# A change to a kernel

A Trainium2 kernel in raw Bass. Each change is traced through the code before it is run; then its result is given, and at the end why.

## The inputs

From the reference program:

~~~python
kernel_name = 'mk_seq_postln_d1_jaxref_r4_360aa1'
_drawn_inputs = setup_inputs
def setup_inputs(seed: int=0):
    np.random.seed(seed)
    _w = jnp.asarray
    def _L0_attn_setup():
        import math
        import jax, jax.numpy as jnp
        import numpy as np
        EPS_SUM = 1e-07
        EPS_NORM = 1e-12
        def _l2norm(x, axis):
            n = jnp.sqrt(jnp.sum(x * x, axis=axis, keepdims=True))
            return x / jnp.maximum(n, EPS_NORM)
        key = jax.random.key(seed)
        ks = jax.random.split(key, 5)
        b, N, C = (4, 1024, 256)
        x = jax.random.normal(ks[0], (b, N, C), dtype=jnp.float32)
        Wqkv = jax.random.normal(ks[1], (C, 3 * C), dtype=jnp.float32) / math.sqrt(C)
        bqkv = jax.random.normal(ks[2], (3 * C,), dtype=jnp.float32) * 0.01
        Wln = jax.random.normal(ks[3], (C, C), dtype=jnp.float32) / math.sqrt(C)
        bln = jax.random.normal(ks[4], (C,), dtype=jnp.float32) * 0.01
        return {'x': x, 'Wqkv': Wqkv, 'bqkv': bqkv, 'Wln': Wln, 'bln': bln}
    _L0_attn_in = _L0_attn_setup()
    def _L0_ffn_setup():
        import jax, jax.numpy as jnp
        import numpy as np
        B, S, D = (4, 1024, 256)
        E, H = (16, 128)
        key = jax.random.key(seed)
        k0, k1, k2, k3 = jax.random.split(key, 4)
        std = 1.0 / np.sqrt(D)
        input_tensor = jax.random.normal(k0, (B, S, D), dtype=jnp.float32)
        expert_sel = jax.random.normal(k1, (E, D), dtype=jnp.float32) * std
        keys = jax.random.normal(k2, (E, D, H), dtype=jnp.float32) * std
        values = jax.random.normal(k3, (E, H, D), dtype=jnp.float32) * (1.0 / np.sqrt(E * H))
        return {'input_tensor': input_tensor, 'expert_sel': expert_sel, 'keys': keys, 'values': values}
    _L0_ffn_in = _L0_ffn_setup()
    _d = {'L0_attn_x': _L0_attn_in['x'], 'L0_attn_Wqkv': _L0_attn_in['Wqkv'], 'L0_attn_bqkv': _L0_attn_in['bqkv'], 'L0_attn_Wln': _L0_attn_in['Wln'], 'L0_attn_bln': _L0_attn_in['bln'], 'L0_ffn_expert_sel': _L0_ffn_in['expert_sel'], 'L0_ffn_keys': _L0_ffn_in['keys'], 'L0_ffn_values': _L0_ffn_in['values']}
    _x0 = _d['L0_attn_x']
    _d['L0_attn_x'] = jax.random.normal(jax.random.fold_in(jax.random.key(seed), 1), (8, 1024, 256), dtype=_x0.dtype)
    del _x0
    return _d
def setup_inputs(seed=0):
    import zlib
    import numpy as np
    out = dict(_drawn_inputs(seed))
    spreads = {}
    factors = {'L0_attn_bln': 8.0}
    for name, (base, spread) in spreads.items():
        noise = np.random.default_rng([zlib.crc32(name.encode()), seed]).standard_normal(out[name].shape)
        drawn = base * np.exp(spread * noise) if base else spread * noise
        out[name] = jnp.asarray(drawn.astype(out[name].dtype))
    for name, factor in factors.items():
        out[name] = (out[name] * factor).astype(out[name].dtype)
    return out
~~~

## The kernel

This version passes the check below. Parts that the changes do not touch are left out, as marked.

~~~python
from contextlib import ExitStack
import concourse.bass as bass
from concourse import mybir
F32 = mybir.dt.float32
F32R = mybir.dt.float32r
ALU = mybir.AluOpType
ACT = mybir.ActivationFunctionType
AX_X = mybir.AxisListType.X
P = 128
B, N, C = 8, 1024, 256
E, H = 16, 128
M = C // P
T = N // P
GT = 4
GN = GT * P
G = T // GT
STEPS = G * E
LAG = 1
LOW = 32
EPS_SUM = 1e-7
EPS_NORM = 1e-12
EPS_LN = 1e-5
LIFT = 2.0 ** 20
WPIECES = 8
WPIECE = 2 * M * E * H // WPIECES
LOOP = dict(
    plan={
        0: [("QT", 2)], 1: [("ZA", 0), ("ZA", 1), ("QT", 3)], 2: [("ZN", 0), ("Y", 4)], 3: [("ZN", 1)], 4: [("Y", 5)],
        5: [("Y", 6), ("XT", 4)], 6: [("Y", 7), ("XT", 5)], 7: [("XT", 6), ("QK", 0)],
        8: [("XT", 7), ("QK", 1)], 9: [("GG", 0)], 10: [("QK", 2), ("GG", 1), ("LG", 1)], 11: [("QK", 3)],
        12: [("GG", 2), ("QK", 4)], 13: [("GG", 3)], 14: [("QK", 5)], 15: [("GG", 4), ("QK", 6)],
        16: [("GG", 5)], 17: [("ZA", 0), ("ZA", 1), ("QK", 7)], 18: [("GG", 6)], 19: [("KS", 0), ("ZN", 0), ("GG", 7)],
        20: [("ZN", 1)], 21: [("KV", 0), ("QT", 0)], 22: [("QT", 1)], 23: [("Y", 0)],
        24: [("Y", 1), ("XT", 0)], 25: [("Y", 2), ("XT", 1)], 26: [("Y", 3)], 27: [("XT", 2), ("XT", 3)],
        29: [("LG", 0)],
    },
    split_xT={4: 0, 9: 1}, split_x={5: 0, 10: 1, 13: 2, 16: 3},
# ... lines 38 to 40 left out
FIRST = dict(
# ... lines 42 to 52 left out
LAST = dict(plan={1: [("ZA", 0), ("ZA", 1), ("ZN", 0), ("ZN", 1)]}, split_xT={}, split_x={}, bias_x={}, scale_q={},
            gpsimd_xT=(), gpsimd_x=())
LAST_STEPS = 3
RING_KINDS = ("QT", "Y", "XT", "LG", "KS", "KV")
FIRST_STEP = min(FIRST["split_xT"])
SETUP_STEPS = (5, 8, 9, 10)
SIGMOID_STEP = 20
PIECE_STEPS = ((-1, 9), (-1, 17), (-1, 20), (0, 0), (0, 2), (0, 3), (0, 5), (0, 7))
PIECE_LO_STEPS = ((-1, 10), (-1, 18), (-1, 21), (0, 1), (0, 3), (0, 4), (0, 6), (0, 8))
PIECE_LOADS = ((-1, 11), (-1, 19), (-1, 24), (0, 1), (0, 3), (0, 4))
def batch_offset(kind, a):
    if kind in ("Y", "XT"):
        return int(a < GT)
    if kind == "QT":
        return int(a < T // 4)
    if kind == "LG":
        return 1 - a
    return 1
def schedule(it):
    if isinstance(it, int) and (it < 0 or it == B):
        return FIRST if it < 0 else LAST
    return LOOP
def stages(it, s):
    out = []
    for kind, a in schedule(it)["plan"].get(s, ()):
        if kind in ("ZA", "ZN"):
            g = 0 if s >= E else -1
            if 0 <= G * it + g < G * B:
                out.append((kind, a, g))
        elif 0 <= it + batch_offset(kind, a) < B:
            out.append((kind, a, batch_offset(kind, a)))
    return out
def ring_uses():
    return [(it, s, kind, a, off) for it in range(-1, B + 1) for s in range(STEPS)
            if not (it < 0 and s < FIRST_STEP) for kind, a, off in stages(it, s) if kind in RING_KINDS]
RING = ring_uses()
RING_AT = {u[:4]: n for n, u in enumerate(RING)}
def build_program(nc, x, xT, wqk, wvT, wln, b_qk, b_v, b_ln, esel, keys, values, ident_in, out):
    with ExitStack() as ctx:
        def sb(name, shape, dt=F32):
            return ctx.enter_context(nc.sbuf_tensor(name, shape, dt))
        def bank(name):
            return ctx.enter_context(nc.psum_tensor(name, [P, 512], F32))
        def sem(name):
            return ctx.enter_context(nc.semaphore(name))
# ... lines 98 to 106 left out
        ones = sb("ones", [P, P])
        eps_ln = sb("eps_ln", [P, 1])
        x_raw = sb("x_raw", [P, T, C])
        xT_raw = sb("xT_raw", [P, M, GN])
        xT_h, xT_l = sb("xT_h", [P, G, M, GN], F32R), sb("xT_l", [P, G, M, GN], F32R)
        x_h, x_l = sb("x_h", [P, 2, C], F32R), sb("x_l", [P, 2, C], F32R)
        qk = sb("qk", [P, 2 * C])
# ... lines 114 to 120 left out
        k2_total, k4_total = sb("k2_total", [P, C]), sb("k4_total", [P, C])
        col_sums = sb("col_sums", [P, 4, 2])
        col_norm, col_scale = sb("col_norm", [P, M, 2]), sb("col_scale", [P, M, 2])
        gT_h, gT_l = k2_h, k2_l
        kvw_h, kvw_l = sb("kvw_h", [P, M, C], F32R), sb("kvw_l", [P, M, C], F32R)
        qT_h, qT_l = sb("qT_h", [P, 2, 2, M, P], F32R), sb("qT_l", [P, 2, 2, M, P], F32R)
        y = sb("y", [P, 2, C])
        y_stats, y_mv = sb("y_stats", [P, 2, 6]), sb("y_mv", [P, 2, 2])
        y_std, y_rstd = sb("y_std", [P, 2]), sb("y_rstd", [P, 2])
        kvw = y
        x1 = sb("x1", [P, T, C])
        x1T_h, x1T_l = sb("x1T_h", [P, G, M, GN], F32R), sb("x1T_l", [P, G, M, GN], F32R)
        sel = sb("sel", [E, GN])
        sel_rows = sb("sel_rows", [P, E // 4, GN])
        sel_all = sb("sel_all", [P, 2, GN])
        gated = sb("gated", [P, GN])
        gated_h, gated_l = sb("gated_h", [P, 2, GN], F32R), sb("gated_l", [P, 2, GN], F32R)
        w_room = sb("w_room", [P, WPIECE])
        z = sb("z", [P, 2, 2, C])
        z_stats, z_mv = sb("z_stats", [P, 2, 2, 6]), sb("z_mv", [P, 2, 2, 2])
        z_std, z_rstd, z_shift = (sb(n, [P, 2, 2]) for n in ("z_std", "z_rstd", "z_shift"))
        w_stage = [w_room[:], z[:].rearrange("p a t c -> p (a t c)")]
        wqk_raw = x1[:, 0:4, :].rearrange("p (m a) c -> p m a c", m=M)
        wvT_raw, wln_raw = x1[:, 4:6, :], x1[:, 6:8, :]
        wqk_flat = wqk_raw.rearrange("p m a c -> p (m a) c")
        wqk_hi_flat = wqk_h[:].rearrange("p m (a c) -> p (m a) c", a=2)
        wqk_lo_flat = wqk_l[:].rearrange("p m (a c) -> p (m a) c", a=2)
        minus_mean, bias_mean = sb("minus_mean", [P, 2 * M]), sb("bias_mean", [P, 2])
        bqk_raw = sel_all[:, 0].rearrange("p (a c) -> p a c", a=2)
        bln_raw = y[:, 1]
        bv_col = sb("bv_col", [P, M])
        bv_wide = y[:, 0].rearrange("p (m n) -> p m n", m=M)
        table_ahead = sb("table_ahead", [P, 2])
        esel_raw = sb("esel_raw", [P, M, E])
        up_bank = [bank("up_bank0"), bank("up_bank1")]
        down_bank = [bank("down_bank0"), bank("down_bank1")]
        qk_bank, g_bank = bank("qk_bank"), bank("g_bank")
        ring_bank = [bank("ring_bank0"), bank("ring_bank1")]
        (w_qk_in, w_v_in, w_ln_in, bias_in, small_in) = map(sem, (
            "w_qk_in", "w_v_in", "w_ln_in", "bias_in", "small_in"))
        piece_in = [sem("piece_in0"), sem("piece_in1")]
        piece_hi, piece_lo = sem("piece_hi"), sem("piece_lo")
        (constants_set, wqk_summed, wqk_mean_set, wqk_hi, wqk_lo, bias_summed, bias_mean_set, qk_bias_set,
         bv_spread, wvl_made, wvl_hi, wvl_lo, esel_hi, esel_lo, bvl_made, bvl_copied, out_bias_set) = map(sem, (
             "constants_set", "wqk_summed", "wqk_mean_set", "wqk_hi", "wqk_lo", "bias_summed",
             "bias_mean_set", "qk_bias_set", "bv_spread", "wvl_made", "wvl_hi", "wvl_lo", "esel_hi",
             "esel_lo", "bvl_made", "bvl_copied", "out_bias_set"))
        x_in, xT_in = [sem("x_in0"), sem("x_in1")], sem("xT_in")
        xT_hi, xT_lo = sem("xT_hi"), sem("xT_lo")
        x_hi, x_lo, x_biased = map(sem, ("x_hi", "x_lo", "x_biased"))
        (qk_projected, qk_biased, q_squared, k_squared, q_fourth, k_eps, k_scaled, k_hi, k_fourth, k_lo,
         k_summed, k4_summed, g_added) = map(sem, (
             "qk_projected", "qk_biased", "q_squared", "k_squared", "q_fourth", "k_eps", "k_scaled",
             "k_hi", "k_fourth", "k_lo", "k_summed", "k4_summed", "g_added"))
        (q_lifted, q_rooted, q_floored, q_max, q_scale_set, g_hi, g_lo, cols_summed, cols_copied,
         cols_rooted, cols_inverted, kv_projected, cols_scaled) = map(sem, (
             "q_lifted", "q_rooted", "q_floored", "q_max", "q_scale_set", "g_hi", "g_lo", "cols_summed",
             "cols_copied", "cols_rooted", "cols_inverted", "kv_projected", "cols_scaled"))
        kv_summed, kv_hi, kv_lo = map(sem, ("kv_summed", "kv_hi", "kv_lo"))
        q_scaled = sem("q_scaled")
        q_transposed, qT_hi, qT_lo = map(sem, ("q_transposed", "qT_hi", "qT_lo"))
        (y_projected, y_added, y_stated, y_aggregated, y_rooted, y_inverted, x1_made, x1_transposed,
         x1T_hi, x1T_lo) = map(sem, (
             "y_projected", "y_added", "y_stated", "y_aggregated", "y_rooted", "y_inverted", "x1_made",
             "x1_transposed", "x1T_hi", "x1T_lo"))
        logits_made, logits_low, logits_summed, sel_made = map(sem, (
            "logits_made", "logits_low", "logits_summed", "sel_made"))
        rows_in = [sem("rows_in%d" % j) for j in range(4)]
        sel_spread, up_made, gate_applied, gated_hi, gated_lo, down_made = map(sem, (
            "sel_spread", "up_made", "gate_applied", "gated_hi", "gated_lo", "down_made"))
        last_out_made = sem("last_out_made")
        last_half_made = sem("last_half_made")
        (z_added, z_stated, z_aggregated, z_rooted, z_inverted, z_shift_made, out_made) = map(sem, (
            "z_added", "z_stated", "z_aggregated", "z_rooted", "z_inverted",
            "z_shift_made", "out_made"))
        stored = [sem("stored0"), sem("stored1")]
        stood = sem("stood")
        spread_ready = sem("spread_ready")
        def tile(b, t):
            return b * T + (t + 1)
        def pair(b, p):
            return b * (T // 2) + (p + 1)
        def half(b, h):
            return b * G + (h + 1)
        def out_pair(it, goff, p):
            return it * (2 * G) + (goff * 2 + p + 1)
        def at_least(eng, sm, count):
            if not isinstance(count, int) or count > 0:
                eng.wait_ge(sm, count)
        def stand_at(eng, sm, count):
            at_least(eng, sm, count)
            if not isinstance(count, int):
                eng.sem_inc(stood, 1)
        def ring_place(it, s, kind, a):
            rep = it if isinstance(it, int) else 1
            n = RING_AT[(rep, s, kind, a)]
            if n < 2:
                return ring_bank[n % 2], None, 0
            pit, ps, pkind, pa, poff = RING[n - 2]
            b = it + (pit - rep) + poff
            read = {"QT": lambda: (qT_lo, pair(b, pa)), "Y": lambda: (y_added, tile(b, pa)),
                    "XT": lambda: (x1T_lo, tile(b, pa)), "LG": lambda: (logits_summed, half(b, pa)),
                    "KS": lambda: (cols_copied, b + 1), "KV": lambda: (kv_summed, b * M + M)}[pkind]()
            return (ring_bank[n % 2],) + read
        def ring_of(it, s, kind, a):
            rep = it if isinstance(it, int) else 1
            return ring_bank[RING_AT[(rep, s, kind, a)] % 2]
        def planned(it, s, kinds):
            return [(k, a, off) for k, a, off in stages(it if isinstance(it, int) else 1, s) if k in kinds]
        def transposed_first(planned_stages):
            return sorted(planned_stages, key=lambda stage: stage[0] != "XT")
        def has(it, off, lo=0):
            return not isinstance(it, int) or lo <= it + off < B
        def run(eng, step):
            for s in range(FIRST_STEP, STEPS):
                step(-1, s)
            for s in range(STEPS):
                step(0, s)
            for it in range(1, B):
                for s in range(STEPS):
                    step(it, s)
            for s in range(LAST_STEPS):
                step(B, s)
        def it_is(it, s, first):
            return isinstance(it, int) and it < 0 and s == first
        def first_iteration(it):
            return isinstance(it, int) and it < 0
        def qk_bank_of(it, t):
            return up_bank[1] if first_iteration(it) and t % 2 else qk_bank
        def qk_of(it, t):
            return gated if first_iteration(it) and t % 2 else qk
        def x_h_of(it, i):
            return gated_h[:, :, 0:C] if first_iteration(it) and i % 2 else x_h[:]
        def x_l_of(it, i):
            return gated_l[:, :, 0:C] if first_iteration(it) and i % 2 else x_l[:]
        def last_iteration(it):
            return isinstance(it, int) and it == B
        def step_exists(it, s, lag=0):
            return not isinstance(it, int) or 0 <= it * STEPS + s - lag < B * STEPS
        def step_no(it, s, lag=0):
            return it * STEPS + (s - lag)
# ... lines 262 to 265 left out
        def piece(i, part):
            flat = (keys_flat, vals_flat)[i % 2]
            return flat[part][:, (i // 2) * WPIECE:(i // 2 + 1) * WPIECE]
        def first_group(it, g):
            return isinstance(it, int) and it == 0 and g == 0
        block = ctx.enter_context(nc.Block())
        @block.sync
        def _(sp):
            def load_half(it, h):
                at_least(sp, xT_lo, half(it + 1, h) - 1)
                sp.dma_start(xT_raw[:], xT[it + 1, :, h]).then_inc(xT_in, 16)
                at_least(sp, y_added, tile(it, GT * h + GT - 1))
                sp.dma_start(x_raw[:, GT * h:GT * h + GT],
                             x_dram[it + 1, :, GT * h:GT * h + GT]).then_inc(x_in[h], 16)
            def load_piece(i):
                src = (keys, values)[i % 2]
                sp.dma_start(w_stage[i % 2], src[:, (i // 2) * WPIECE:(i // 2 + 1) * WPIECE]
                             ).then_inc(piece_in[i % 2], 16)
            def store_pair(it, goff, p):
                if last_iteration(it):
                    sp.wait_ge(out_made, 2 * out_pair(it, goff, -1) + p + 1)
                    sp.wait_ge(last_out_made, p + 1)
                else:
                    at_least(sp, out_made, 2 * out_pair(it, goff, p))
                g = goff % G
                b = it + (goff - g) // G
                t = GT * g + 2 * p
                sp.dma_start(out_dram[b, :, t:t + 2], z[:, p]).then_inc(stored[p], 16)
            def move_rows(it, off, g):
                stand_at(sp, sel_made, half(it + off, g))
                at_least(sp, sel_spread, (it + off) * STEPS + g * E)
                for j in (1, 2, 3, 0):
                    sp.dma_start(sel_rows[0:P:32, j], sel[j:E:4, :]).then_inc(rows_in[j], 16)
            sp.dma_start(wqk_raw, wqk).then_inc(w_qk_in, 16)
            sp.dma_start(xT_raw[:], xT[0, :, 0]).then_inc(xT_in, 16)
            sp.dma_start(bqk_raw, b_qk.partition_broadcast(P)).then_inc(bias_in, 16)
            sp.dma_start(x_raw[:, 0:GT], x_dram[0, :, 0:GT]).then_inc(x_in[0], 16)
            sp.dma_start(wvT_raw, wvT).then_inc(w_v_in, 16)
            sp.dma_start(wln_raw, wln).then_inc(w_ln_in, 16)
            for dst, src in ((bln_raw, b_ln.partition_broadcast(P)), (bv_col[:], b_v), (esel_raw[:], esel),
                             (ident[:], ident_in)):
                sp.dma_start(dst, src).then_inc(small_in, 16)
            load_half(-1, 1)
            for i in range(2):
                load_piece(i)
            def step(it, s):
                if isinstance(it, int) and (it, s) in PIECE_LOADS:
                    i = 2 + PIECE_LOADS.index((it, s))
                    sp.wait_ge(piece_lo, i - 1)
                    load_piece(i)
                if s == 0 and has(it, 1):
                    load_half(it, 0)
                if s == 7 and has(it, 1) and not (isinstance(it, int) and it < 0):
                    load_half(it, 1)
                for kind, a, off in planned(it, s, ("LG", "ZN")):
                    if kind == "LG":
                        move_rows(it, off, a)
                    else:
                        store_pair(it, off, a)
            run(sp, step)
            for p in range(2):
                sp.wait_ge(stored[p], 16 * G * B)
        @block.gpsimd
        def _(pool):
            nc.gpsimd.memset(ones[:], 1.0).then_inc(constants_set, 1)
            nc.gpsimd.memset(eps_ln[:], EPS_LN).then_inc(constants_set, 1)
            nc.gpsimd.memset(esel_h[:].bitcast(F32), 0.0).then_inc(constants_set, 1)
            nc.gpsimd.memset(esel_hl[:].bitcast(F32), 0.0).then_inc(constants_set, 1)
            for s in range(FIRST_STEP, STEPS):
                if FIRST["split_x"].get(s - 1) in FIRST["gpsimd_x"]:
                    i = FIRST["split_x"][s - 1]
                    pool.wait_ge(x_hi, i + 1)
                    nc.gpsimd.tensor_tensor(x_l_of(-1, i), x_raw[:, 2 * i:2 * i + 2], x_h_of(-1, i).bitcast(F32),
                                            ALU.subtract).then_inc(x_lo, 1)
                if FIRST["split_xT"].get(s - 1) in FIRST["gpsimd_xT"]:
                    h = FIRST["split_xT"][s - 1]
                    pool.wait_ge(xT_hi, h + 1)
                    nc.gpsimd.tensor_tensor(xT_l[:, h], xT_raw[:], xT_h[:, h].bitcast(F32),
                                            ALU.subtract).then_inc(xT_lo, 1)
                for kind, t, off in planned(-1, s - 1, ("QK",)):
                    if t > 0:
                        pool.wait_ge(k_fourth, tile(0, t))
                        pool.wait_ge(k4_summed, tile(0, t - 1))
                        nc.gpsimd.tensor_tensor(k4_total[:], k4_total[:], k4[:], ALU.add).then_inc(k4_summed, 1)
            def spread_group(grp):
                for e in range(E):
                    stand_at(pool, gate_applied, grp * E + (e - 1))
                    i, j = divmod(e, 4)
                    if e == 0:
                        stand_at(pool, sel_made, grp + 1)
                        row = sel[0:1, :]
                    else:
                        if e <= 4:
                            stand_at(pool, rows_in[j], grp * 16 + 16)
                        row = sel_rows[32 * i:32 * i + 1, j]
                    nc.gpsimd.partition_broadcast(sel_all[:, e % 2], row, P).then_inc(sel_spread, 1)
            pool.wait_ge(qk_bias_set, 2)
            nc.gpsimd.partition_broadcast(sel_all[:, 1, 0:P], ones[0:1, :], P).then_inc(spread_ready, 1)
            pool.wait_ge(spread_ready, 1)
            spread_group(0)
            for grp in range(1, B * G):
                spread_group(grp)
        @block.scalar
        def _(act):
            def copy(dst, src, **kw):
                return nc.scalar.activation(dst, src, ACT.Copy, **kw)
            def wqk_split_hi():
                act.wait_ge(wqk_mean_set, 1)
                for i in range(2 * M):
                    nc.scalar.activation(wqk_hi_flat[:, i], wqk_flat[:, i], ACT.Identity,
                                         bias=minus_mean[:, i:i + 1]).then_inc(wqk_hi, 1)
            def wvl_esel_hi():
                act.wait_ge(wvl_made, 1)
                copy(wvl_h[:].rearrange("p m c -> p (m c)"), down_bank[0][:]).then_inc(wvl_hi, 1)
                act.wait_ge(constants_set, 4)
                act.wait_ge(small_in, 64)
                copy(esel_hl[:, :, 0:E], esel_raw[:])
                copy(esel_h[:, :, 0:E], esel_raw[:]).then_inc(esel_hi, 1)
            def weights_hi(i):
                act.wait_ge(piece_in[i % 2], 16 * (i // 2 + 1))
                copy(piece(i, 0), w_stage[i % 2]).then_inc(piece_hi, 1)
            def split_hi(it, s):
                sch = schedule(it)
                if s in sch["split_xT"] and has(it, 1):
                    h = sch["split_xT"][s]
                    at_least(act, xT_in, (it + 1) * (16 * G) + 16 * (h + 1))
                    at_least(act, y_projected, tile(it, GT * h + GT - 1))
                    copy(xT_h[:, h], xT_raw[:]).then_inc(xT_hi, 1)
                if s in sch["split_x"] and has(it, 1):
                    i = sch["split_x"][s]
                    at_least(act, x_in[i // 2], (it + 1) * 16 + 16)
                    at_least(act, g_added, tile(it + 1, 2 * i - (3 if first_iteration(it) else 1)))
                    copy(x_h_of(it, i), x_raw[:, 2 * i:2 * i + 2]).then_inc(x_hi, 1)
            def squares(it, b, t):
                n = tile(b, t)
# ... lines 401 to 412 left out
            def k_normalised_hi(b, t):
                n = tile(b, t)
                act.wait_ge(k_scaled, n)
                at_least(act, g_added, n - 2)
                at_least(act, kv_projected, b)
                copy(k2_h[:, t % 2], k2[:, t % 2], scale=k_scale[:, t % 2:t % 2 + 1]).then_inc(k_hi, 1)
                at_least(act, k4_summed, n - 1)
                nc.scalar.activation(k4[:], k2[:, t % 2], ACT.Square,
                                     scale=k_scale[:, t % 2:t % 2 + 1]).then_inc(k_fourth, 1)
            def early(it, s):
                for kind, t, off in planned(it, s - 1, ("QK", "KS", "LG")):
                    if kind == "LG":
                        act.wait_ge(logits_summed, half(it + off, t))
                        nc.scalar.activation(sel[:], sel[:], ACT.Sigmoid).then_inc(sel_made, 1)
                    elif kind == "QK":
                        k_normalised_hi(it + off, t)
                        if t == T - 1:
                            act.wait_ge(q_lifted, it + off + 1)
                            nc.scalar.activation(q_root[:], q4_lifted[:], ACT.Sqrt).then_inc(q_rooted, 1)
                    else:
                        act.wait_ge(cols_copied, it + off + 1)
                        nc.scalar.activation(col_norm[:], col_sums[:, 0:M], ACT.Sqrt).then_inc(cols_rooted, 1)
            def late(it, s):
                for kind, a, off in planned(it, s - 1, ("ZN",)):
                    n = out_pair(it, off, a)
                    act.wait_ge(z_shift_made, n)
                    for i in range(2 if not last_iteration(it) else 1):
                        nc.scalar.activation(z[:, a, i], z[:, a, i], ACT.Identity, bias=z_shift[:, a, i:i + 1],
                                             scale=z_rstd[:, a, i:i + 1]).then_inc(out_made, 1)
                for kind, a, off in transposed_first(
                        planned(it, s, ("QK", "GG", "KV", "QT", "Y", "XT", "LG", "ZN"))):
                    b = it + off
                    if kind == "QK":
                        squares(it, b, a)
                    elif kind == "GG" and a == T - 1:
                        act.wait_ge(g_added, tile(b, a))
                        copy(gT_h[:].rearrange("p m c -> p (m c)"), g_bank[:]).then_inc(g_hi, 1)
                    elif kind == "KV":
                        for m in range(M):
                            act.wait_ge(kv_summed, b * M + m + 1)
                            act.wait_ge(cols_scaled, b + 1)
                            at_least(act, y_projected, b * T)
                            copy(kvw_h[:, m], kvw[:, m], scale=col_scale[:, m, 0:1]).then_inc(kv_hi, 1)
                    elif kind == "QT":
                        act.wait_ge(q_transposed, pair(b, a))
                        at_least(act, y_projected, tile(b, 2 * a - 3))
                        copy(qT_h[:, a % 2].rearrange("p t m n -> p (t m n)"),
                             ring_of(it, s, kind, a)[:]).then_inc(qT_hi, 1)
                    elif kind == "Y":
                        act.wait_ge(y_aggregated, tile(b, a))
                        nc.scalar.activation(y_std[:, a % 2:a % 2 + 1], y_mv[:, a % 2, 1:2], ACT.Sqrt,
                                             bias=eps_ln[:]).then_inc(y_rooted, 1)
                    elif kind == "XT":
                        g, i = divmod(a, GT)
                        act.wait_ge(x1_transposed, tile(b, a))
                        at_least(act, up_made, (b - 1) * STEPS + (g + 1) * E)
                        copy(x1T_h[:, g, :, i * P:(i + 1) * P],
                             ring_of(it, s, kind, a)[:, 0:C].rearrange("p (m n) -> p m n", m=M)
                             ).then_inc(x1T_hi, 1)
                    elif kind == "LG":
                        act.wait_ge(logits_made, half(b, a))
                        for j in range(4):
                            at_least(act, rows_in[j], b * (16 * G) + 16 * a)
                        at_least(act, sel_spread, b * STEPS + a * E - (E - 1))
                        copy(sel[:], ring_of(it, s, kind, a)[LOW:LOW + E, :]).then_inc(logits_low, 1)
                    elif kind == "ZN":
                        n = out_pair(it, off, a)
                        act.wait_ge(z_aggregated, 2 * n)
                        nc.scalar.activation(z_std[:, a], z_mv[:, a, :, 1], ACT.Sqrt,
                                             bias=eps_ln[:]).then_inc(z_rooted, 1)
            def step(it, s):
                early(it, s)
                if step_exists(it, s):
                    f = step_no(it, s)
                    act.wait_ge(gate_applied, f + 1)
                    at_least(act, down_made, f - 1)
                    copy(gated_h[:, s % 2], gated[:]).then_inc(gated_hi, 1)
                late(it, s)
                if it_is(it, s, 4):
                    wqk_split_hi()
                split_hi(it, s)
                if it_is(it, s, SIGMOID_STEP):
                    nc.scalar.activation(table_ahead[:, 1:2], eps_ln[:], ACT.Sigmoid)
                if it_is(it, s, SETUP_STEPS[2]):
                    wvl_esel_hi()
                if isinstance(it, int) and (it, s) in PIECE_STEPS:
                    weights_hi(PIECE_STEPS.index((it, s)))
            act.wait_ge(constants_set, 4)
# ... lines 501 to 503 left out
        def _(dve):
            V = nc.vector
            def wqk_split_lo():
                dve.wait_ge(w_qk_in, 16)
                V.tensor_reduce(minus_mean[:], wqk_flat, AX_X, ALU.add).then_inc(wqk_summed, 1)
                dve.wait_ge(wqk_summed, 1)
                V.tensor_scalar(minus_mean[:], minus_mean[:], -1.0 / C, None, ALU.mult).then_inc(wqk_mean_set, 1)
                dve.wait_ge(wqk_mean_set, 1)
                for i in range(2 * M):
                    dve.wait_ge(wqk_hi, i + 1)
                    V.scalar_tensor_tensor(out=wqk_lo_flat[:, i], in0=wqk_flat[:, i], scalar=minus_mean[:, i:i + 1],
                                           in1=wqk_hi_flat[:, i].bitcast(F32), op0=ALU.add,
                                           op1=ALU.subtract).then_inc(wqk_lo, 1)
            def centre_qk_bias():
                dve.wait_ge(bias_in, 16)
                V.tensor_reduce(bias_mean[:], bqk_raw, AX_X, ALU.add).then_inc(bias_summed, 1)
                dve.wait_ge(bias_summed, 1)
                V.tensor_scalar(bias_mean[:], bias_mean[:], 1.0 / C, None, ALU.mult).then_inc(bias_mean_set, 1)
                dve.wait_ge(bias_mean_set, 1)
                for a in range(2):
                    V.tensor_scalar(qk_bias[:, a * C:(a + 1) * C], bqk_raw[:, a], bias_mean[:, a:a + 1],
                                    None, ALU.subtract).then_inc(qk_bias_set, 1)
            def spread_bv():
                dve.wait_ge(qk_bias_set, 2)
                dve.wait_ge(small_in, 64)
                dve.wait_ge(constants_set, 4)
                for m in range(M):
                    V.tensor_scalar(bv_wide[:, m], ones[:], bv_col[:, m:m + 1], None,
                                    ALU.mult).then_inc(bv_spread, 1)
# ... lines 533 to 545 left out
            def split_lo(it, s):
                sch = schedule(it)
                if s - 1 in sch["split_xT"] and has(it, 1) and sch["split_xT"][s - 1] not in sch["gpsimd_xT"]:
                    h = sch["split_xT"][s - 1]
                    dve.wait_ge(xT_hi, half(it + 1, h))
                    V.tensor_tensor(xT_l[:, h], xT_raw[:], xT_h[:, h].bitcast(F32),
                                    ALU.subtract).then_inc(xT_lo, 1)
# ... lines 553 to 563 left out
            def add_qk_bias(it, s):
                for kind, t, off in planned(it, s, ("QK",)):
                    dve.wait_ge(qk_projected, tile(it + off, t))
                    at_least(dve, q_fourth, tile(it + off, t) - (2 if first_iteration(it) else 1))
                    V.tensor_tensor(qk_of(it, t)[:], qk_bank_of(it, t)[:], qk_bias[:], ALU.add).then_inc(qk_biased, 1)
            def layer_norm(dst, src, mv, rstd):
                return V.tensor_scalar(dst, src, mv[:, 0:1], rstd, ALU.subtract, ALU.mult)
# ... lines 571 to 584 left out
            def finish_ys(it, s):
                ys = planned(it, s, ("Y",))
                for _, a, off in ys:
                    dve.wait_ge(y_rooted, tile(it + off, a))
                    V.reciprocal(y_rstd[:, a % 2:a % 2 + 1], y_std[:, a % 2:a % 2 + 1]).then_inc(y_inverted, 1)
                for _, a, off in ys:
                    dve.wait_ge(y_inverted, tile(it + off, a))
                    at_least(dve, x1_transposed, tile(it + off - 1, a))
                    layer_norm(x1[:, a], y[:, a % 2], y_mv[:, a % 2],
                               y_rstd[:, a % 2:a % 2 + 1]).then_inc(x1_made, 1)
            def early(it, s):
                for kind, a, off in transposed_first(
# ... lines 597 to 601 left out
                    if kind == "QK":
# ... lines 603 to 608 left out
                        if a == T - 1:
                            dve.wait_ge(q_fourth, tile(b, a))
                            V.tensor_scalar(q4_lifted[:], q4_sum[:], LIFT * LIFT, 1e-30, ALU.mult,
                                            ALU.max).then_inc(q_lifted, 1)
                            V.tensor_scalar(q_floor[:], q_sum[:], EPS_SUM, EPS_NORM * LIFT, ALU.add,
                                            ALU.mult).then_inc(q_floored, 1)
# ... lines 615 to 655 left out
            def add_zs(it, s):
                for kind, a, off in planned(it, s, ("ZA",)):
# ... lines 658 to 661 left out
                    else:
                        dve.wait_ge(down_made, it * STEPS + (off + 1) * E)
                    at_least(dve, stored[a], it * (16 * G) + off * 16)
                    if isinstance(it, int) and it == 0:
# ... lines 666 to 669 left out
            def late(it, s):
                if not first_iteration(it):
                    add_qk_bias(it, s)
                for kind, a, off in planned(it, s - 1, ("QK",)):
# ... lines 674 to 695 left out
                    if a == T - 1:
                        b = it + off
                        dve.wait_ge(q_rooted, b + 1)
                        dve.wait_ge(q_floored, b + 1)
                        V.tensor_tensor(q_root[:], q_root[:], q_floor[:], ALU.max).then_inc(q_max, 1)
                        dve.wait_ge(q_max, b + 1)
                        V.reciprocal(q_scale[:], q_root[:]).then_inc(q_scale_set, 1)
                for kind, a, off in planned(it, s, ("KS", "KV", "Y", "LG", "ZN")):
                    b = it + off
                    if kind == "Y":
                        if (kind, a, off) == planned(it, s, ("Y",))[0]:
                            add_ys(it, s)
                    if kind == "KS":
                        dve.wait_ge(cols_summed, b + 1)
                        sums = ring_of(it, s, kind, a)
                        V.tensor_scalar(col_sums[:, 0:M].rearrange("p a b -> p (a b)"), sums[:, 0:2 * M],
                                        EPS_NORM ** 2, None, ALU.max)
                        V.tensor_copy(col_sums[:, M:2 * M].rearrange("p a b -> p (a b)"),
                                      sums[:, 2 * M:4 * M]).then_inc(cols_copied, 1)
                    elif kind == "KV":
                        dve.wait_ge(kv_projected, b + 1)
                        dve.wait_ge(cols_copied, b + 1)
                        for m in range(M):
                            V.scalar_tensor_tensor(out=kvw[:, m], in0=bvl[:], scalar=col_sums[:, M + m, 0:1],
                                                   in1=ring_of(it, s, kind, a)[:, m * C:(m + 1) * C],
                                                   op0=ALU.mult, op1=ALU.add).then_inc(kv_summed, 1)
                    elif kind == "LG":
                        dve.wait_ge(logits_low, half(b, a))
                        V.tensor_tensor(sel[:], ring_of(it, s, kind, a)[0:E, :], sel[:],
                                        ALU.add).then_inc(logits_summed, 1)
                    elif kind == "ZN":
                        n = out_pair(it, off, a)
                        dve.wait_ge(z_added, n)
                        for i in range(2):
                            V.bn_stats(z_stats[:, a, i], z[:, a, i]).then_inc(z_stated, 1)
                        for i in range(2):
                            stand_at(dve, z_stated, 2 * n - 1 + i)
                            V.bn_aggr(z_mv[:, a, i], z_stats[:, a, i]).then_inc(z_aggregated, 1)
                if s in schedule(it)["scale_q"] and has(it, 1):
                    for t in schedule(it)["scale_q"][s]:
                        dve.wait_ge(q_scale_set, it + 2)
                        V.tensor_scalar(q2[:, t], q2[:, t], q_scale[:, t:t + 1], LIFT, ALU.mult,
                                        ALU.mult).then_inc(q_scaled, 1)
            def weights_lo(i):
                dve.wait_ge(piece_hi, i + 1)
                V.tensor_tensor(piece(i, 1), w_stage[i % 2], piece(i, 0).bitcast(F32),
                                ALU.subtract).then_inc(piece_lo, 1)
            def step(it, s):
# ... lines 744 to 747 left out
                    wqk_split_lo()
                split_lo(it, s)
                if it_is(it, s, 5):
                    centre_qk_bias()
                if it_is(it, s, SETUP_STEPS[0]):
                    spread_bv()
                if it_is(it, s, SETUP_STEPS[3]):
                    wvl_esel_lo()
                add_zs(it, s)
                if step_exists(it, s):
                    f = step_no(it, s)
                    dve.wait_ge(up_made, f + 1)
                    dve.wait_ge(sel_spread, f + 1)
                    at_least(dve, gated_lo, f)
                    V.scalar_tensor_tensor(out=gated[:], in0=up_bank[s % 2][:], scalar=0.0,
                                           in1=sel_all[:, s % 2], op0=ALU.max,
                                           op1=ALU.mult).then_inc(gate_applied, 1)
                late(it, s)
                if step_exists(it, s):
                    dve.wait_ge(gated_hi, f + 1)
                    V.tensor_tensor(gated_l[:, s % 2], gated[:],
                                    gated_h[:, s % 2].bitcast(F32), ALU.subtract).then_inc(gated_lo, 1)
                if isinstance(it, int) and (it, s) in PIECE_LO_STEPS:
                    weights_lo(PIECE_LO_STEPS.index((it, s)))
            run(dve, step)
        @block.tensor
        def _(pe):
            mm = nc.tensor.matmul
            def product(dst, pairs, start, stop=True, **kw):
                n = 3 * len(pairs)
                i = 0
                for (lh, ll), (rh, rl) in pairs:
                    for lhs, rhs in ((lh, rh), (lh, rl), (ll, rh)):
                        last = mm(dst, lhs, rhs, start=start and i == 0, stop=stop and i == n - 1, **kw)
                        i += 1
                return last
            def both(hi, lo, *index):
                return hi[index], lo[index]
# ... lines 786 to 799 left out
            ALL = slice(None)
            def layer1(it, s):
                for kind, a, off in planned(it, s, ("QK", "GG", "KS", "KV", "QT", "Y", "XT", "LG")):
# ... lines 803 to 807 left out
                    if kind == "QK":
                        h, i = divmod(a, GT)
                        pe.wait_ge(xT_lo, half(b, h))
                        at_least(pe, qk_biased, tile(b, a) - (2 if first_iteration(it) else 1))
                        product(qk_bank_of(it, a)[:], [(both(xT_h, xT_l, ALL, h, m, slice(i * P, (i + 1) * P)),
# ... lines 813 to 878 left out
            def step(it, s):
                if step_exists(it, s):
# ... lines 881 to 887 left out
                    product(up_bank[s % 2][:], [(both(keys_h, keys_l, ALL, e, m, ALL),
                                                 both(x1T_h, x1T_l, ALL, g, m, ALL)) for m in range(M)],
                            start=True).then_inc(up_made, 1)
                layer1(it, s)
                if it_is(it, s, SETUP_STEPS[1]):
                    make_wvl()
                if step_exists(it, s, LAG):
                    e = (s - LAG) % E
                    f = step_no(it, s, LAG)
                    grp = 2 * it + (s - LAG) // E
                    pe.wait_ge(gated_lo, f + 1)
                    if first_group(it, (s - LAG) // E) and e % (E // 4) == 0:
                        pe.wait_ge(piece_lo, 2 * (e // 4) + 2)
                    r = (s - LAG) % 2
                    for t in range(GT):
# ... lines 903 to 907 left out
                        last = product(down_bank[a][:, i * C:(i + 1) * C],
# ... lines 909 to 911 left out
                                       skip_group_check=True)
                    last.then_inc(down_made, 1)
            run(pe, step)
def kernel(**inputs):
# ... lines 916 to 918 left out
    def given(name):
        return np.asarray(inputs["L0_" + name])
    def chunked(w):
        return w.reshape(-1, P, w.shape[-1]).transpose(1, 0, 2)
# ... lines 923 to 941 left out
    aps = [nc.dram_tensor("in_" + name, a.shape, mybir.dt.from_np(a.dtype), kind="ExternalInput").ap()
           for name, a in arrays.items()]
    out = nc.dram_tensor("out", (B, N, C), F32, kind="ExternalOutput").ap()
# ... lines 945 to 948 left out
~~~

## The check

Each version is built for the chip and then run in the instruction-level simulator with its race detector on. The run must end, and the outputs must be finite and agree with the reference within bounds. A version can fail by a data race, a semaphore race, a deadlock, NaN or inf, wrong values, a read of memory that it has not written, or a refusal by the build. The simulator fills memory that was never written with NaN and refuses most reads of bytes that still belong to an earlier tile.

## Change 1, to the kernel above

~~~diff
--- before.py
+++ after.py
@@ -16,6 +16,8 @@
 G = T // GT
 STEPS = G * E
 LAG = 1
+SPREAD = 4
+AHEAD = 2
 LOW = 32
 EPS_SUM = 1e-7
 EPS_NORM = 1e-12
@@ -130,9 +132,9 @@
         kvw = y
         x1 = sb("x1", [P, T, C])
         x1T_h, x1T_l = sb("x1T_h", [P, G, M, GN], F32R), sb("x1T_l", [P, G, M, GN], F32R)
-        sel = sb("sel", [E, GN])
-        sel_rows = sb("sel_rows", [P, E // 4, GN])
-        sel_all = sb("sel_all", [P, 2, GN])
+        sel = sb("sel", [E, G, GN])
+        sel_all = sb("sel_all", [P, SPREAD, GN])
+        sel_out = nc.dram_tensor("sel_out", (G, E, GN), F32, kind="Internal").ap()
         gated = sb("gated", [P, GN])
         gated_h, gated_l = sb("gated_h", [P, 2, GN], F32R), sb("gated_l", [P, 2, GN], F32R)
         w_room = sb("w_room", [P, WPIECE])
@@ -146,7 +148,7 @@
         wqk_hi_flat = wqk_h[:].rearrange("p m (a c) -> p (m a) c", a=2)
         wqk_lo_flat = wqk_l[:].rearrange("p m (a c) -> p (m a) c", a=2)
         minus_mean, bias_mean = sb("minus_mean", [P, 2 * M]), sb("bias_mean", [P, 2])
-        bqk_raw = sel_all[:, 0].rearrange("p (a c) -> p a c", a=2)
+        bqk_raw = sel_all[:, SPREAD - 1].rearrange("p (a c) -> p a c", a=2)
         bln_raw = y[:, 1]
         bv_col = sb("bv_col", [P, M])
         bv_wide = y[:, 0].rearrange("p (m n) -> p m n", m=M)
@@ -185,9 +187,10 @@
              "x1_transposed", "x1T_hi", "x1T_lo"))
         logits_made, logits_low, logits_summed, sel_made = map(sem, (
             "logits_made", "logits_low", "logits_summed", "sel_made"))
-        rows_in = [sem("rows_in%d" % j) for j in range(4)]
-        sel_spread, up_made, gate_applied, gated_hi, gated_lo, down_made = map(sem, (
-            "sel_spread", "up_made", "gate_applied", "gated_hi", "gated_lo", "down_made"))
+        sel_written = sem("sel_written")
+        spread_in = [sem("spread_in%d" % j) for j in range(SPREAD)]
+        up_made, gate_applied, gated_hi, gated_lo, down_made = map(sem, (
+            "up_made", "gate_applied", "gated_hi", "gated_lo", "down_made"))
         last_out_made = sem("last_out_made")
         last_half_made = sem("last_half_made")
         (z_added, z_stated, z_aggregated, z_rooted, z_inverted, z_shift_made, out_made) = map(sem, (
@@ -195,7 +198,6 @@
             "z_shift_made", "out_made"))
         stored = [sem("stored0"), sem("stored1")]
         stood = sem("stood")
-        spread_ready = sem("spread_ready")
         def tile(b, t):
             return b * T + (t + 1)
         def pair(b, p):
@@ -291,11 +293,17 @@
                 b = it + (goff - g) // G
                 t = GT * g + 2 * p
                 sp.dma_start(out_dram[b, :, t:t + 2], z[:, p]).then_inc(stored[p], 16)
-            def move_rows(it, off, g):
-                stand_at(sp, sel_made, half(it + off, g))
-                at_least(sp, sel_spread, (it + off) * STEPS + g * E)
-                for j in (1, 2, 3, 0):
-                    sp.dma_start(sel_rows[0:P:32, j], sel[j:E:4, :]).then_inc(rows_in[j], 16)
+            def write_sel(it, off, g):
+                sp.wait_ge(sel_made, half(it + off, g))
+                sp.dma_start(sel_out[g], sel[:, g]).then_inc(sel_written, 16)
+            def spread(it, s):
+                f = it * STEPS + s + AHEAD
+                grp, e = divmod(f, E)
+                if e == 0:
+                    sp.wait_ge(sel_written, (grp + 1) * 16)
+                at_least(sp, gate_applied, f - SPREAD + 1)
+                sp.dma_start(sel_all[:, f % SPREAD],
+                             sel_out[grp % G, e].partition_broadcast(P)).then_inc(spread_in[f % SPREAD], 16)
             sp.dma_start(wqk_raw, wqk).then_inc(w_qk_in, 16)
             sp.dma_start(xT_raw[:], xT[0, :, 0]).then_inc(xT_in, 16)
             sp.dma_start(bqk_raw, b_qk.partition_broadcast(P)).then_inc(bias_in, 16)
@@ -315,13 +323,14 @@
                     load_piece(i)
                 if s == 0 and has(it, 1):
                     load_half(it, 0)
-                if s == 7 and has(it, 1) and not (isinstance(it, int) and it < 0):
+                if s == 8 and has(it, 1) and it >= 0:
                     load_half(it, 1)
-                for kind, a, off in planned(it, s, ("LG", "ZN")):
-                    if kind == "LG":
-                        move_rows(it, off, a)
-                    else:
-                        store_pair(it, off, a)
+                if 0 <= it * STEPS + s + AHEAD < B * STEPS:
+                    spread(it, s)
+                for kind, a, off in planned(it, s, ("LG",)):
+                    write_sel(it, off, a)
+                for kind, a, off in planned(it, s if last_iteration(it) else s - 2, ("ZN",)):
+                    store_pair(it, off, a)
             run(sp, step)
             for p in range(2):
                 sp.wait_ge(stored[p], 16 * G * B)
@@ -347,24 +356,6 @@
                         pool.wait_ge(k_fourth, tile(0, t))
                         pool.wait_ge(k4_summed, tile(0, t - 1))
                         nc.gpsimd.tensor_tensor(k4_total[:], k4_total[:], k4[:], ALU.add).then_inc(k4_summed, 1)
-            def spread_group(grp):
-                for e in range(E):
-                    stand_at(pool, gate_applied, grp * E + (e - 1))
-                    i, j = divmod(e, 4)
-                    if e == 0:
-                        stand_at(pool, sel_made, grp + 1)
-                        row = sel[0:1, :]
-                    else:
-                        if e <= 4:
-                            stand_at(pool, rows_in[j], grp * 16 + 16)
-                        row = sel_rows[32 * i:32 * i + 1, j]
-                    nc.gpsimd.partition_broadcast(sel_all[:, e % 2], row, P).then_inc(sel_spread, 1)
-            pool.wait_ge(qk_bias_set, 2)
-            nc.gpsimd.partition_broadcast(sel_all[:, 1, 0:P], ones[0:1, :], P).then_inc(spread_ready, 1)
-            pool.wait_ge(spread_ready, 1)
-            spread_group(0)
-            for grp in range(1, B * G):
-                spread_group(grp)
         @block.scalar
         def _(act):
             def copy(dst, src, **kw):
@@ -423,7 +414,7 @@
                 for kind, t, off in planned(it, s - 1, ("QK", "KS", "LG")):
                     if kind == "LG":
                         act.wait_ge(logits_summed, half(it + off, t))
-                        nc.scalar.activation(sel[:], sel[:], ACT.Sigmoid).then_inc(sel_made, 1)
+                        nc.scalar.activation(sel[:, t], sel[:, t], ACT.Sigmoid).then_inc(sel_made, 1)
                     elif kind == "QK":
                         k_normalised_hi(it + off, t)
                         if t == T - 1:
@@ -471,10 +462,8 @@
                              ).then_inc(x1T_hi, 1)
                     elif kind == "LG":
                         act.wait_ge(logits_made, half(b, a))
-                        for j in range(4):
-                            at_least(act, rows_in[j], b * (16 * G) + 16 * a)
-                        at_least(act, sel_spread, b * STEPS + a * E - (E - 1))
-                        copy(sel[:], ring_of(it, s, kind, a)[LOW:LOW + E, :]).then_inc(logits_low, 1)
+                        at_least(act, sel_written, b * (16 * G) + 16 * (a - 1))
+                        copy(sel[:, a], ring_of(it, s, kind, a)[LOW:LOW + E, :]).then_inc(logits_low, 1)
                     elif kind == "ZN":
                         n = out_pair(it, off, a)
                         act.wait_ge(z_aggregated, 2 * n)
@@ -721,7 +710,7 @@
                                                    op0=ALU.mult, op1=ALU.add).then_inc(kv_summed, 1)
                     elif kind == "LG":
                         dve.wait_ge(logits_low, half(b, a))
-                        V.tensor_tensor(sel[:], ring_of(it, s, kind, a)[0:E, :], sel[:],
+                        V.tensor_tensor(sel[:, a], ring_of(it, s, kind, a)[0:E, :], sel[:, a],
                                         ALU.add).then_inc(logits_summed, 1)
                     elif kind == "ZN":
                         n = out_pair(it, off, a)
@@ -757,10 +746,10 @@
                 if step_exists(it, s):
                     f = step_no(it, s)
                     dve.wait_ge(up_made, f + 1)
-                    dve.wait_ge(sel_spread, f + 1)
+                    dve.wait_ge(spread_in[f % SPREAD], 16 * (f // SPREAD + 1))
                     at_least(dve, gated_lo, f)
                     V.scalar_tensor_tensor(out=gated[:], in0=up_bank[s % 2][:], scalar=0.0,
-                                           in1=sel_all[:, s % 2], op0=ALU.max,
+                                           in1=sel_all[:, s % SPREAD], op0=ALU.max,
                                            op1=ALU.mult).then_inc(gate_applied, 1)
                 late(it, s)
                 if step_exists(it, s):
~~~

### Trace

1. The diff, hunk by hunk.
   - Constants: adds `SPREAD = 4`, `AHEAD = 2`.
   - Buffers: `sel` becomes `[E, G, GN]`, `sel_rows` goes, `sel_all` grows from 2 to 4 slots, DRAM `sel_out` `(G, E, GN)` is new.
   - `bqk_raw` moves from slot 0 to slot 3 of `sel_all`.
   - Semaphores: `rows_in` (4), `sel_spread` and `spread_ready` go; `sel_written` and `spread_in` (4) come.
   - Sync queue: `write_sel` and `spread` replace `move_rows`; the second half load moves from step 7 to 8; stores move two steps later.
   - GpSimd: the whole broadcast loop goes.
   - ScalarE and VectorE: `sel` is indexed by half; the low-logit copy waits on `sel_written`; the gate waits on `spread_in[f % SPREAD]` and reads `sel_all[:, s % SPREAD]`.

2. Space and operands. Per partition, `sel` goes from 2 to 4 KiB, `sel_all` from 4 to 8 KiB, and 8 KiB of `sel_rows` vanishes: 2 KiB less. Semaphores fall by one. `sel[:, a]` is `[16, 512]`, as `sel[:]` was, so the copy, add and sigmoid keep their shapes, and the add still has one PSUM input. `sel_out[grp % G, e].partition_broadcast(P)` is a 512-element row repeated 128 times; the Trainium skill's DMA page forbids repeated destinations but allows a repeating source. `b_ln.partition_broadcast(P)` already has this form.

3. Does each gate read the right slot? `f = it * 32 + s`, and 32 divides by 4, so `s % 4 == f % 4`. Spread f is issued at sync step f−2. First trips: f=0 at (-1,30), slot 0; f=1 at (-1,31); f=2 at (0,0); f=3 at (0,1). Middle: f=100 gives group 6, e=4, slot 0. Last: f=255 is issued at (7,29), group 15, e=15, slot 3; (7,30) would give 256 and is skipped by `< B * STEPS`.

4. Can a spread overwrite a slot still being read? Slot f%4 was last read by gate f−4. `at_least(sp, gate_applied, f - SPREAD + 1)` asks for f−3 gates, hence gates 0 to f−4. For f=4 the count is 1, gate 0. Closed.

5. Can two DMAs share `spread_in[j]` in flight? Spread f+4 waits until gate f has completed, and gate f waited for `16 * (f // SPREAD + 1)`. For f=0 that is 16, for f=4 it is 32, for f=255 it is 1024. The first DMA's full 16 is therefore consumed before the next starts, which is the one-semaphore-per-slot discipline.

6. Is `bqk_raw` in slot 3 read before spread 3 lands? The raw bias is read in `centre_qk_bias` at VectorE step (-1,5). The removed pool `wait_ge(qk_bias_set, 2)` used to guard this. Now spread 3 has no gate count (3−4+1=0). However `spread_bv` on VectorE also has `dve.wait_ge(qk_bias_set, 2)`, at (-1,5), before its later `logits_summed`. ScalarE waits on that for `sel_made`; sync waits on it in `write_sel`, before any spread. The chain orders the read before the overwrite.

7. Writes of `sel_out` and `sel`. `write_sel` runs after `sel_made` for that half and adds 16. Spread with e=0 waits `(grp + 1) * 16`. In the loop, `("LG", 1)` is at step 10 and `("LG", 0)` at 29; the e=0 spreads are at sync steps 14 and 30. Each write is thus waited for before the next, so the counter never has two in flight. ScalarE's rewrite of `sel[:, a]` waits `b*32 + 16*(a-1)`: b=1, a=0 needs 16, the write of half 0; b=1, a=1 needs 32, the write of half 1. Correct.

8. Does a write of `sel_out[g]` overtake reads of it two groups earlier? Half (b,1) is written at step 10 of b; the last reader of (b−1,1) is f=32b−1. In that same step sync has already waited `gate_applied >= 32b+9`, so gate 32b−1 and its DMA are complete. For (b,0), step 29 of b−1, the margin is 13 gates or more.

9. Does sync now block itself? At step 29 spread 31 goes out before `write_sel`. The sigmoid is in ScalarE `early` of step 30, ahead of its wait for gate 30; gates through 31 already have spreads. At step 10, spread 12 precedes the write, and the sigmoid is at ScalarE step 11. No cycle.

10. The first iteration. The plan of `FIRST` is left out. An `("LG", 0)` at step 30 would place its write after the spread that waits for it, and sync would hang; at 29 or earlier it works. Nothing printed puts it at 30.

11. Piece loads on the same queue. At (0,1) sync waits `piece_lo` 4, made at the end of VectorE (0,1), which needs spread 1, issued at (-1,31). At (0,3) it waits 5, end of VectorE (0,3), needing spread 3 from (0,1). At (0,4) it waits 6, needing spread 4 from (0,2). All are already issued, and the pieces they split were loaded earlier.

12. Half load at step 8. It waits `xT_lo` for half 0 (VectorE step 5) and `y_added` for tile 7 (planned at step 6; the body of `add_ys` is left out). Gates 6 to 9 were spread by sync step 7. ScalarE splits the half at step 9, and its `xT_in` wait holds it until the load lands.

13. Late stores. ZN at 2, 3, 19, 20 is now stored at 4, 5, 21, 22; `planned(it, s - 2)` keeps the offset of the planned step. `out_made` comes in ScalarE `late` of 3, 4, 20, 21, so sync at step 4 waits for step 3, whose gate was spread at sync step 1. Reuse of `z` still waits: `at_least(dve, stored[a], it * (16 * G) + off * 16)` at VectorE steps 1 and 17, well after. The last iteration keeps step 1, within its three steps.

14. Removed pool waits. What remains on GpSimd (`x_lo`, `xT_lo`, `k4_summed`) has counted semaphores of its own. VectorE's former ordering after `sel_made` through the pool now comes through sync and `spread_in`.

15. Weighing. No printed line gives a race, a miscount or a cycle. The riskiest new access is the broadcast into `sel_all`, closed by `at_least(sp, gate_applied, f - SPREAD + 1)` and the gate's `spread_in` wait. The leftover risk is a hang from the unseen first plan. The forecast is a pass.

Verdict before the run: it passes the check (chance of passing: 84 in 100).

### Result

The version passed the check. It also gave the right result on a Trainium2 chip.

## Why change 1 passed

A near version deadlocked:

~~~text
DeadlockException: Deadlock detected!
simulate(): machine quiescent with 5 timeline(s) still parked — deadlock:
  Core 0: SP waits for an instruction of its own.
  Core 0: SP is stuck at I-158 (EventSemaphore, just before kernel.py:305): sel_written (Sem181) is 32 and must be >= 48. SP I-161 (DMACopy, kernel.py:298) would add 16, but comes 2 instructions after this wait, on the same engine; 13 more instructions would add to it.
  Core 0: DVE is stuck at I-4140 (EventSemaphore, just before kernel.py:751): spread_in0 (Sem182) is 128 and must be >= 144. SP I-159 (DMACopy, kernel.py:305) would add 16, but comes 1 instruction after I-158, where SP is stuck; 55 more instructions would add to it.
[cut]
~~~

From that version to this one:

~~~diff
--- before.py
+++ after.py
@@ -18,5 +18,5 @@
 LAG = 1
 SPREAD = 4
-AHEAD = 3
+AHEAD = 2
 LOW = 32
 EPS_SUM = 1e-7
@@ -326,10 +326,10 @@
                 if s == 8 and has(it, 1) and it >= 0:
                     load_half(it, 1)
-                for kind, a, off in planned(it, s - 1, ("LG",)):
+                if 0 <= it * STEPS + s + AHEAD < B * STEPS:
+                    spread(it, s)
+                for kind, a, off in planned(it, s, ("LG",)):
                     write_sel(it, off, a)
                 for kind, a, off in planned(it, s if last_iteration(it) else s - 2, ("ZN",)):
                     store_pair(it, off, a)
-                if 0 <= it * STEPS + s + AHEAD < B * STEPS:
-                    spread(it, s)
             run(sp, step)
             for p in range(2):
~~~

The easiest place to break is the sync queue. The e=0 spread waits for `sel_written`, and the DMA that raises it is issued on that same queue. So every `write_sel` must precede the spread that needs it; this rule comes from the code and the message.

For group 2 (f=32) the spread falls at step 30 with `AHEAD = 2`. `("LG", 0)` is planned at step 29, and `write_sel` uses `planned(it, s, ("LG",))`, so it is issued one step earlier. That write waits for the sigmoid in ScalarE's `early` of step 30, ahead of its gate 30 wait. The sigmoid needs VectorE's step 29, whose spread was issued at step 27.

The near version had `AHEAD = 3`, which puts spread 32 at step 29, and `planned(it, s - 1, ("LG",))`, which puts the write at step 30. The message shows that order: SP stuck with `sel_written` at 32, needing 48 = (2+1)·16, while I-161, the write, comes 2 instructions later on SP. VectorE starves on `spread_in0` at 128, needing 144 = 16·(32//4+1), which is gate 32.

Slot reuse is kept by `at_least(sp, gate_applied, f - SPREAD + 1)`. The version also gave the right result on the chip.

The trace in hindsight. Steps 7 and 9 decided it: writes at 10 and 29 precede the spreads at 14 and 30, and the sigmoid depends on no later spread. One number in step 8, "the margin is 13 gates or more", does not follow from the `gate_applied` wait used there. At step 29, spread 31 has waited for 28 gates of that iteration and 16 are needed, a margin of 12; the `sel_made` wait in `write_sel` comes after gate 29 and makes it 14, so the order holds.

Step 10 rested on the left-out `FIRST` plan. The near run settles it too: group 0 was written before its spread at (-1,29), although the write came one step after its plan, so the plan step is at most 28. Step 12 rested partly on the unseen `add_ys`; the pass shows no hang there.

To carry over. When a queue issues both a DMA and an earlier-prefetching consumer that waits for that DMA's semaphore, compute the step of each from the lookahead and the plan, and check that the producer comes first in program order without needing anything behind that wait.
